# A change to a kernel

A Trainium2 kernel in Tile for eight cores. Each change is traced through the code before it is run; then its result is given, and at the end why.

## The inputs

From the reference program:

~~~python
kernel_name = 'mk_xattn_ffn_d1_seqx_r8_b92c80'
~~~

The reference program's inputs, by name, type and shape, before any split over the cores:

~~~text
x: bfloat16 [64, 64, 256]
ctx_2048: bfloat16 [64, 64, 256]
L0_xattn_Wq: bfloat16 [256, 256]
L0_xattn_Wk: bfloat16 [64, 256]
L0_xattn_Wv: bfloat16 [64, 256]
L0_xattn_Wfc: bfloat16 [256, 256]
L0_xattn_bfc: bfloat16 [256]
L0_ffn_gate_w: bfloat16 [8, 256]
L0_ffn_w1: bfloat16 [8, 256, 352]
L0_ffn_w2: bfloat16 [8, 176, 256]
L0_ffn_sw1: bfloat16 [176, 256]
L0_ffn_sw2: bfloat16 [176, 256]
L0_ffn_sw3: bfloat16 [256, 176]
~~~

## The kernel

This version passes the check below.

~~~python
import contextlib
import numpy as np
import concourse.bass as bass
from concourse import mybir
from concourse.libnrt import logical_to_physical_core_id, PhysicalAddress, get_dma_mask_from_physical
F32 = mybir.dt.float32
BF16 = mybir.dt.bfloat16
U32 = mybir.dt.uint32
ALU = mybir.AluOpType
ACT = mybir.ActivationFunctionType
AX = mybir.AxisListType
ENG = mybir.EngineType
EPS = 1e-5
def input_shard_spec():
    sh = (("core_a", "core_b", "hbm"), None, None)
    return {"x": sh, "ctx_2048": sh}
def kernel(tc, ins, outs):
    nc = tc.nc
    out = outs[0]
    V, S, T, G = nc.vector, nc.scalar, nc.tensor, nc.gpsimd
    p = np.arange(128)
    f32c = np.zeros((128, 16), np.float32)
    for j in range(4):
        f32c[:, j] = ((p % 32) // 8 == j)
    f32c[:, 4:12] = np.arange(8)[None, :]
    f32c_d = nc.inline_tensor(f32c, "f32_c")
    with contextlib.ExitStack() as es:
        cp = es.enter_context(tc.tile_pool(name="cp", bufs=1))
        wp = es.enter_context(tc.tile_pool(name="wp", bufs=1))
        ap_ = es.enter_context(tc.tile_pool(name="ap", bufs=1))
        hp_ = es.enter_context(tc.tile_pool(name="hp", bufs=2))
        ps = es.enter_context(tc.tile_pool(name="ps", bufs=1, space=bass.MemoryType.PSUM))
        def bs(name, shape=(128, 512), dt=F32):
            return ps.tile(list(shape), dt, name=name, tag="s", bufs=5)
        def bm(name, shape=(128, 512), dt=F32):
            return ps.tile(list(shape), dt, name=name, tag="m", bufs=3)
        recv = [ap_.tile([128, 8, 256], BF16, name=f"recv{c}") for c in range(4)]
        xs = ap_.tile([128, 4, 256], BF16, name="xs")
        cs = ap_.tile([128, 4, 256], BF16, name="cs")
        ident = cp.tile([128, 128], BF16, name="ident")
        fc = cp.tile([128, 16], F32, name="fc")
        wq = wp.tile([128, 2, 256], BF16, name="wq")
        wkv = wp.tile([128, 256], BF16, name="wkv")
        wfc = wp.tile([128, 2, 256], BF16, name="wfc")
        bfc = cp.tile([128, 256], BF16, name="bfc")
        gw = wp.tile([8, 256], BF16, name="gw")
        swa = wp.tile([128, 2, 256], BF16, name="swa")
        swb = wp.tile([112, 256], BF16, name="swb")
        sw3 = wp.tile([128, 2, 176], BF16, name="sw3")
        w1 = wp.tile([128, 8, 2, 352], BF16, name="w1")
        w2 = wp.tile([128, 11, 256], BF16, name="w2")
        w1p = wp.tile([128, 2, 2, 11, 8, 16], BF16, name="w1p")
        xv = ins["x"].rearrange("(c b) s d -> (b s) c d", b=2)
        cv = ins["ctx_2048"].rearrange("(c b) s d -> (b s) c d", b=2)
        es.enter_context(tc.manual_schedule(engines={ENG.PE, ENG.Activation, ENG.DVE, ENG.Pool, ENG.SP}))
        def w1_load(e):
            nc.sync.dma_start(out=w1[:, e:e + 2].rearrange("p e k n -> p (e k) n"),
                              in_=ins["L0_ffn_w1"][e:e + 2].rearrange("e (k p) n -> p (e k) n", p=128))
        nhalf = cp.tile([128, 4], F32, name="nhalf")
        avg = cp.tile([128, 128], BF16, name="avg")
        nones = cp.tile([128, 128], BF16, name="nones")
        vbd = ap_.tile([128, 8, 8, 2, 9], BF16, name="vbd")
        hT = ap_.tile([128, 13, 512], BF16, name="hT")
        sw3bT = wp.tile([128, 256], BF16, name="sw3bT")
        nc.sync.dma_start(out=xs[:, 0:2, :], in_=xv[:, 0:2, :])
        nc.scalar.dma_start(out=cs[:, 0:2, :], in_=cv[:, 0:2, :])
        S.preload_act_table(ACT.Exp)
        nc.gpsimd.dma_start(out=wkv[0:64, :], in_=ins["L0_xattn_Wk"][:, :])
        nc.gpsimd.dma_start(out=wkv[64:128, :], in_=ins["L0_xattn_Wv"][:, :])
        G.memset(nhalf[:], -0.5)
        G.memset(ident[:], 0.0)
        G.affine_select(out=ident[:], in_=ident[:], pattern=[[-1, 128]], base=0, channel_multiplier=1,
                        compare_op=ALU.not_equal, fill=1.0)
        nc.gpsimd.dma_start(out=fc[:], in_=f32c_d[:, :])
        nc.gpsimd.dma_start(out=gw[:], in_=ins["L0_ffn_gate_w"][:, :])
        nc.sync.dma_start(out=wq[:], in_=ins["L0_xattn_Wq"].rearrange("(t p) i -> p t i", p=128))
        nc.sync.dma_start(out=xs[:, 2:4, :], in_=xv[:, 2:4, :])
        nc.scalar.dma_start(out=cs[:, 2:4, :], in_=cv[:, 2:4, :])
        nc.sync.dma_start(out=wfc[:], in_=ins["L0_xattn_Wfc"].rearrange("(t p) i -> p t i", p=128))
        for e in range(0, 8, 2):
            w1_load(e)
            if e == 0:
                nc.sync.dma_start(out=bfc[:], in_=ins["L0_xattn_bfc"][:].unsqueeze(0).broadcast_to([128, 256]))
        nc.sync.dma_start(out=swa[:, 0, :], in_=ins["L0_ffn_sw1"][0:128, :])
        nc.sync.dma_start(out=swa[:, 1, :], in_=ins["L0_ffn_sw2"][0:128, :])
        V.memset(hT[:, 12, :], 0.0)
        V.memset(avg[:], 1.0 / 128)
        V.memset(swb[:], 0.0)
        nc.sync.dma_start(out=sw3[:], in_=ins["L0_ffn_sw3"].rearrange("(t p) i -> p t i", p=128))
        nc.sync.dma_start(out=swb[0:48, :], in_=ins["L0_ffn_sw1"][128:176, :])
        nc.sync.dma_start(out=swb[64:112, :], in_=ins["L0_ffn_sw2"][128:176, :])
        for e in range(8):
            nc.sync.dma_start(out=w2[16 * e:16 * e + 16], in_=ins["L0_ffn_w2"][e].rearrange("(t i) h -> i t h", i=16))
        V.memset(vbd[:], 0.0)
        for jp in range(2):
            V.memset(vbd[64 * jp:64 * jp + 64, :, :, jp, 8:9], 1.0)
        if True:
            mv1 = ap_.tile([128, 4, 2], F32, name="mv1")
            mv2 = ap_.tile([128, 4, 2], F32, name="mv2")
            rs1 = ap_.tile([128, 4], F32, name="rs1")
            rs2 = ap_.tile([128, 4], F32, name="rs2")
            def stats(c0, c1, src, mv, rs, joint=True):
                sts = [hp_.tile([128, 6], F32, name="st", bufs=4) for _ in range(c0, c1)]
                for c in range(c0, c1):
                    V.bn_stats(out=sts[c - c0][:], in_=src[:, c, :])
                for c in range(c0, c1):
                    V.bn_aggr(out=mv[:, c, :], in_=sts[c - c0][:])
                ve = hp_.tile([128, c1 - c0], F32, name="ve")
                V.tensor_scalar_add(ve[:], mv[:, c0:c1, 1], EPS)
                if joint:
                    G.tensor_tensor(out=rs[:, c0:c1], in0=ve[:], in1=nhalf[:, 0:c1 - c0], op=ALU.pow)
                else:
                    for c in range(c0, c1):
                        G.tensor_tensor(out=rs[:, c:c + 1], in0=ve[:, c - c0:c - c0 + 1], in1=nhalf[:, 0:1], op=ALU.pow)
            def norm(c, src, dst, mv, rs):
                V.tensor_scalar(out=dst[:, c, :], in0=src[:, c, :], scalar1=mv[:, c, 0:1], scalar2=rs[:, c:c + 1],
                                op0=ALU.subtract, op1=ALU.mult)
            ctxT = ap_.tile([128, 2, 512], BF16, name="ctxT")
            kT = ap_.tile([128, 2, 512], BF16, name="kT")
            km = ap_.tile([128, 2, 8, 4, 64], BF16, name="km")
            xn = ap_.tile([128, 4, 256], BF16, name="xn")
            xnT = ap_.tile([128, 2, 512], BF16, name="xnT")
            xT = ap_.tile([128, 2, 512], BF16, name="xT")
            qT = ap_.tile([128, 2, 512], BF16, name="qT")
            wkT = wp.tile([128, 2, 8, 4, 8], BF16, name="wkT")
            wvT = wp.tile([128, 2, 64], BF16, name="wvT")
            wqT = wp.tile([128, 2, 256], BF16, name="wqT")
            def transp(pt, src, c0, c1):
                for c in range(c0, c1):
                    for k in range(2):
                        T.transpose(pt[:, k, (c - c0) * 128:(c - c0 + 1) * 128],
                                    src[:, c, k * 128:(k + 1) * 128], ident[:])
            def ctx_t(c0, c1):
                n = (c1 - c0) * 128
                pt = bs("pctx", (128, 2, n), BF16)
                transp(pt, cs, c0, c1)
                S.copy(ctxT[:, :, c0 * 128:c1 * 128], pt[:])
            def kproj(c0, c1):
                n = (c1 - c0) * 128
                sl = slice(c0 * 128, c1 * 128)
                pk = bs("pk", (128, 2, n))
                for t in range(2):
                    for k in range(2):
                        T.matmul(pk[:, t, :], lhsT=wkT[:, k, 4 * t:4 * t + 4].rearrange("p a b c -> p (a b c)"),
                                 rhs=ctxT[:, k, sl], start=(k == 0), stop=(k == 1))
                S.copy(kT[:, :, sl], pk[:])
            def kmask(c0, c1):
                sl = slice(c0 * 128, c1 * 128)
                nb = 2 * (c1 - c0)
                for j in range(4):
                    V.tensor_scalar_mul(km[:, :, 2 * c0:2 * c1, j, :],
                                        kT[:, :, sl].rearrange("p t (b q) -> p t b q", b=nb), fc[:, j:j + 1])
            def vproj(c0, c1):
                pv = bm("pv", (128, c1 - c0, 64))
                for c in range(c0, c1):
                    for k in range(2):
                        T.matmul(pv[:, c - c0, :], lhsT=ctxT[:, k, c * 128:(c + 1) * 128],
                                 rhs=wvT[:, k, :], start=(k == 0), stop=(k == 1))
                vv = vbd[:].rearrange("p (c b) g jp e -> p c b g jp e", b=2)
                for b in range(2):
                    for jp in range(2):
                        V.tensor_copy(vv[64 * jp:64 * jp + 64, c0:c1, b, :, jp, 0:8],
                                      pv[64 * b:64 * b + 64].rearrange("p c (g d) -> p c g d", g=8))
            def xn_t(c0, c1):
                n = (c1 - c0) * 128
                pt = bs("pxn", (128, 2, n), BF16)
                transp(pt, xn, c0, c1)
                V.tensor_copy(xnT[:, :, c0 * 128:c1 * 128], pt[:])
            def qproj(c0, c1):
                n = (c1 - c0) * 128
                sl = slice(c0 * 128, c1 * 128)
                pq = bs("pq", (128, 2, n))
                for t in range(2):
                    for k in range(2):
                        T.matmul(pq[:, t, :], lhsT=wqT[:, k, t * 128:(t + 1) * 128], rhs=xnT[:, k, sl],
                                 start=(k == 0), stop=(k == 1))
                S.copy(qT[:, :, sl], pq[:])
            def x_t(c0, c1, eng):
                n = (c1 - c0) * 128
                pt = bm("pxT", (128, 2, n), BF16)
                transp(pt, xs, c0, c1)
                eng(xT[:, :, c0 * 128:c1 * 128], pt[:])
            isq = 1.0 / float(np.sqrt(8.0))
            PT = ap_.tile([128, 4, 4, 2, 2, 2, 64], BF16, name="PT")
            rec = ap_.tile([128, 4, 32], F32, name="rec")
            x2 = ap_.tile([128, 4, 256], F32, name="x2")
            x2n = ap_.tile([128, 4, 256], BF16, name="x2n")
            x2nT = ap_.tile([128, 2, 512], BF16, name="x2nT")
            tl = ap_.tile([128, 4, 8], F32, name="tl")
            wfcT = wp.tile([128, 2, 256], BF16, name="wfcT")
            gT = wp.tile([128, 2, 8], BF16, name="gT")
            bfcT = wp.tile([128, 2, 128], BF16, name="bfcT")
            gwh = wp.tile([128, 2, 8], BF16, name="gwh")
            gwl = wp.tile([128, 2, 8], BF16, name="gwl")
            sgn = wp.tile([128, 8], F32, name="sgn")
            sc = {}
            def scores(units):
                for u in units:
                    sc[u] = bs("sc", (128, 2, 2, 2, 64))
                for t in range(2):
                    for jh in range(2):
                        for b in range(2):
                            for u in units:
                                c, r = divmod(u, 4)
                                tok = c * 128 + b * 64
                                T.matmul(sc[u][:, t, jh, b, :],
                                         lhsT=km[32 * r:32 * r + 32, t, 2 * c + b, 2 * jh:2 * jh + 2, :].rearrange("p j q -> p (j q)"),
                                         rhs=qT[32 * r:32 * r + 32, t, tok:tok + 64], start=True, stop=True)
            def exps(units):
                for u in units:
                    c, r = divmod(u, 4)
                    S.activation(PT[:, c, r].rearrange("p t jh b q -> p (t jh b q)"),
                                 sc[u][:].rearrange("p t jh b q -> p (t jh b q)"), ACT.Exp, scale=isq)
            st_ = {}
            def pvs(c):
                po = bm("po", (128, 8, 2, 2, 9))
                for g in range(8):
                    for jh in range(2):
                        for b in range(2):
                            T.matmul(po[64 * b:64 * b + 64, g, jh], lhsT=PT[:, c, g % 4, g // 4, jh, b, :],
                                     rhs=vbd[:, 2 * c + b, g], start=True, stop=True)
                pov = po[:].rearrange("p g jh jp e -> p (g jh jp) e")
                V.reciprocal(rec[:, c, :], pov[:, :, 8])
                ao = hp_.tile([128, 32, 8], BF16, name="ao")
                V.tensor_tensor(out=ao[:], in0=pov[:, :, 0:8],
                                in1=rec[:, c, :].unsqueeze(2).broadcast_to([128, 32, 8]), op=ALU.mult)
                st_[c] = ao
            aTs = ap_.tile([128, 4, 2, 128], BF16, name="aTs")
            def tail_a(c, eng):
                ao = st_[c]
                pa = bm("pa", (128, 2, 128), BF16)
                for k in range(2):
                    T.transpose(pa[:, k, :], ao[:, 16 * k:16 * k + 16].rearrange("p a d -> p (a d)"), ident[:])
                eng(aTs[:, c], pa[:])
            def tail_b(c):
                px = bm("px", (128, 256))
                T.matmul(px[:], lhsT=avg[:], rhs=bfc[:], start=True, stop=False)
                for k in range(2):
                    T.matmul(px[:], lhsT=aTs[:, c, k, :], rhs=wfcT[:, k, :], start=False, stop=(k == 1))
                V.tensor_tensor(out=x2[:, c, :], in0=px[:], in1=xs[:, c, :], op=ALU.add)
                stats(c, c + 1, x2, mv2, rs2)
            def tail_c(c):
                norm(c, x2, x2n, mv2, rs2)
            def logits(c0, c1):
                pl = bm("pl", (128, 2, 8))
                for c in range(c0, c1):
                    sl = slice(c * 128, (c + 1) * 128)
                    o = pl[:, c - c0, :]
                    for k in range(2):
                        T.matmul(o, lhsT=xT[:, k, sl], rhs=gT[:, k, :], start=(k == 0), stop=False)
                    for k in range(2):
                        T.matmul(o, lhsT=bfcT[:, k, :], rhs=gT[:, k, :], start=False, stop=False)
                    for k in range(2):
                        T.matmul(o, lhsT=aTs[:, c, k, :], rhs=gwl[:, k, :], start=False, stop=False)
                    for k in range(2):
                        T.matmul(o, lhsT=aTs[:, c, k, :], rhs=gwh[:, k, :], start=False, stop=(k == 1))
                for c in range(c0, c1):
                    V.scalar_tensor_tensor(out=tl[:, c, :], in0=sgn[:], scalar=mv2[:, c, 0:1], in1=pl[:, c - c0, :],
                                           op0=ALU.mult, op1=ALU.add)
            def tail2(c, eng):
                p2 = bm("p2", (128, 2, 128), BF16)
                transp(p2, x2n, c, c + 1)
                eng(x2nT[:, :, c * 128:(c + 1) * 128], p2[:])
            mx = ap_.tile([128, 4, 8], F32, name="mx")
            ix = ap_.tile([128, 4, 8], U32, name="ix")
            dd = ap_.tile([128, 4, 8], F32, name="dd")
            th = ap_.tile([128, 4, 8], F32, name="th")
            ee = ap_.tile([128, 4, 8], F32, name="ee")
            zz = ap_.tile([128, 4], F32, name="zz")
            tt = ap_.tile([128, 4], F32, name="tt")
            ixf = ap_.tile([128, 4, 2], F32, name="ixf")
            oh = ap_.tile([128, 2, 4, 8], F32, name="oh")
            cw = ap_.tile([128, 4, 8], F32, name="cw")
            cwx = ap_.tile([128, 4, 8, 16], BF16, name="cwx")
            cwb = ap_.tile([128, 512], BF16, name="cwb")
            def router1(c0, c1):
                n = c1 - c0
                cl = slice(c0, c1)
                for c in range(c0, c1):
                    V.max(mx[:, c, :], tl[:, c, :])
                    V.max_index(ix[:, c, :], mx[:, c, :], tl[:, c, :])
                V.tensor_tensor(out=dd[:, cl], in0=mx[:, cl], in1=mx[:, cl, 0:1].broadcast_to([128, n, 8]),
                                op=ALU.subtract)
                V.tensor_tensor(out=dd[:, cl], in0=dd[:, cl], in1=rs2[:, cl].unsqueeze(2).broadcast_to([128, n, 8]),
                                op=ALU.mult)
                S.activation(th[:, cl], dd[:, cl], ACT.Tanh, scale=0.5)
                V.tensor_copy(ixf[:, cl], ix[:, cl, 0:2])
                for k in range(2):
                    V.tensor_tensor(out=oh[:, k, cl], in0=ixf[:, cl, k:k + 1].broadcast_to([128, n, 8]),
                                    in1=fc[:, 4:12].unsqueeze(1).broadcast_to([128, n, 8]), op=ALU.is_equal)
            def router2(c0, c1):
                n = c1 - c0
                cl = slice(c0, c1)
                V.tensor_scalar(out=ee[:, cl], in0=th[:, cl], scalar1=-1.0, scalar2=1.0, op0=ALU.mult, op1=ALU.add)
                V.reciprocal(ee[:, cl], ee[:, cl])
                V.scalar_tensor_tensor(out=ee[:, cl], in0=th[:, cl], scalar=1.0, in1=ee[:, cl],
                                       op0=ALU.add, op1=ALU.mult)
                V.tensor_reduce(zz[:, cl], ee[:, cl], axis=AX.X, op=ALU.add)
                V.tensor_tensor(out=tt[:, cl], in0=ee[:, cl, 0], in1=ee[:, cl, 1], op=ALU.add)
                V.scalar_tensor_tensor(out=tt[:, cl], in0=zz[:, cl], scalar=1e-20, in1=tt[:, cl],
                                       op0=ALU.mult, op1=ALU.add)
                V.reciprocal(tt[:, cl], tt[:, cl])
                for k in range(2):
                    V.tensor_tensor(out=oh[:, k, cl], in0=oh[:, k, cl], in1=ee[:, cl, k:k + 1].broadcast_to([128, n, 8]),
                                    op=ALU.mult)
                V.tensor_tensor(out=cw[:, cl], in0=oh[:, 0, cl], in1=oh[:, 1, cl], op=ALU.add)
                for c in range(c0, c1):
                    V.tensor_scalar_mul(cwx[:, c], cw[:, c].unsqueeze(2).broadcast_to([128, 8, 16]), tt[:, c:c + 1])
            def router3(c0, c1):
                n = c1 - c0
                pcw = bm("pcw", (128, n * 128), BF16)
                for c in range(c0, c1):
                    T.transpose(pcw[:, (c - c0) * 128:(c - c0 + 1) * 128], cwx[:, c].rearrange("p e i -> p (e i)"), ident[:])
                S.copy(cwb[:, c0 * 128:c1 * 128], pcw[:])
            swaT = wp.tile([128, 2, 2, 128], BF16, name="swaT")
            swbT = wp.tile([128, 2, 112], BF16, name="swbT")
            sw3aT = wp.tile([128, 256], BF16, name="sw3aT")
            def up_mm(dst, t, w, sl):
                for k in range(2):
                    if t < 11:
                        l = w1p[:, k, w, t].rearrange("p e i -> p (e i)")
                    else:
                        l = swaT[:, w, k, :]
                    T.matmul(dst, lhsT=l, rhs=x2nT[:, k, sl], start=(k == 0), stop=(k == 1))
            def up(ts, c0, c1, pool_mul):
                n = (c1 - c0) * 128
                nt = len(ts)
                sl = slice(c0 * 128, c1 * 128)
                gu = bs("gu", (128, 2, nt, n))
                if ts == [12]:
                    for k in range(2):
                        T.matmul(gu[0:112, 0, 0, :], lhsT=swbT[:, k, :], rhs=x2nT[:, k, sl], start=(k == 0), stop=(k == 1))
                    sg = hp_.tile([128, nt, n], BF16, name="sg", bufs=4)
                    S.activation(sg[0:48], gu[0:48, 0], ACT.Silu)
                    V.tensor_tensor(out=hT[0:48, 12, sl], in0=sg[0:48, 0], in1=gu[64:112, 0, 0], op=ALU.mult)
                    return lambda: None
                for w in range(2):
                    for i, t in enumerate(ts):
                        up_mm(gu[:, w, i, :], t, w, sl)
                sg = hp_.tile([128, nt, n], BF16, name="sg", bufs=4)
                S.activation(sg[:], gu[:, 0], ACT.Silu)
                if ts[0] >= 11:
                    V.tensor_tensor(out=hT[:, ts[0], sl].unsqueeze(1), in0=sg[:], in1=gu[:, 1], op=ALU.mult)
                    return lambda: None
                hu = hp_.tile([128, nt, n], BF16, name="hu", bufs=6)
                V.tensor_tensor(out=hu[:], in0=sg[:], in1=gu[:, 1], op=ALU.mult)
                return lambda: mul(ts, sl, nt, n, hu, G if pool_mul else V)
            def mul(ts, sl, nt, n, hu, eng):
                eng.tensor_tensor(out=hT[:, ts[0]:ts[0] + nt, sl], in0=hu[:],
                                  in1=cwb[:, sl].unsqueeze(1).broadcast_to([128, nt, n]), op=ALU.mult)
            def down(py, ci, c, t, first, last):
                sl = slice(c * 128, (c + 1) * 128)
                r = w2[:, t, :] if t < 11 else (sw3aT[:] if t == 11 else sw3bT[:])
                T.matmul(py[:, ci, :], lhsT=hT[:, t, sl], rhs=r, start=first, stop=last)
            ov = out.rearrange("(r c b) s d -> c (b s) r d", r=8, c=4)
            def send(py, ci, c):
                V.tensor_tensor(out=recv[c][:, 0, :], in0=py[:, ci, :], in1=x2[:, c, :], op=ALU.add)
                for arm in tc.SwitchCoreId([ENG.Pool, ENG.SP], n=256):
                    rank = arm.logical % 8
                    if rank == 0:
                        if c == 0:
                            cc.wait_entry_barrier(synchronizes=[r[:] for r in recv])
                        cc.wait_inc(cc.sems[c], inc_total(arm), acquire=[recv[c][:]])
                        nc.sync.dma_start(out=ov[c], in_=recv[c][:])
                    else:
                        dst = PhysicalAddress.from_phys(
                            logical_to_physical_core_id(arm.logical - rank, arm.node_id_4), node_id=arm.node_id_4)
                        cc.remote_dma(recv[c][:, rank, :], recv[c][:, 0, :], remote_sem=cc.sems[c],
                                      pid=dst.pnc, routing_id=dst.rid,
                                      dma_engine_mask=get_dma_mask_from_physical(arm.pa.phys, dst.phys))
            def w1_perm(e, k):
                G.tensor_copy(w1p[:, k, :, :, e, :],
                              w1[:, e, k, :].rearrange("p (w t i) -> p w t i", w=2, t=11))
            def gate_weights():
                pg = bm("pg", (128, 2, 8 + 128), BF16)
                for k in range(2):
                    T.transpose(pg[:, k, 0:8], gw[:, k * 128:(k + 1) * 128], ident[0:8, 0:8])
                for k in range(2):
                    T.transpose(pg[:, k, 8:136], bfc[:, k * 128:(k + 1) * 128], ident[:])
                V.tensor_copy(gT[:], pg[:, :, 0:8])
                V.tensor_copy(bfcT[:], pg[:, :, 8:136])
            def gate_fold():
                pgw = bm("pgw", (128, 3, 8))
                for k in range(2):
                    for o in range(2):
                        T.matmul(pgw[:, k, :], lhsT=wfc[:, o, k * 128:(k + 1) * 128], rhs=gT[:, o, :],
                                 start=(o == 0), stop=(o == 1))
                for k in range(2):
                    T.matmul(pgw[:, 2, :], lhsT=nones[:], rhs=gT[:, k, :], start=(k == 0), stop=(k == 1))
                V.tensor_copy(gwh[:], pgw[:, 0:2, :])
                V.tensor_copy(sgn[:], pgw[:, 2, :])
                V.tensor_tensor(out=gwl[:], in0=pgw[:, 0:2, :], in1=gwh[:], op=ALU.subtract)
            def wT4(dst, src, name, eng):
                pt = bs(name, (128, 2, 256), BF16)
                for o in range(2):
                    for k in range(2):
                        T.transpose(pt[:, k, o * 128:(o + 1) * 128], src[:, o, k * 128:(k + 1) * 128], ident[:])
                eng(dst, pt[:])
            def perms(lo, hi):
                for i in range(lo, hi):
                    w1_perm(i // 2, i % 2)
            junk = bm("junk")
            for _ in range(6):
                T.matmul(junk[:], lhsT=avg[:], rhs=hT[:, 12, :], start=True, stop=True)
            stats(0, 2, xs, mv1, rs1, joint=False)
            ctx_t(0, 2)
            pkv = bm("pkv", (128, 2, 128), BF16)
            for k in range(2):
                T.transpose(pkv[:, k, :], wkv[:, k * 128:(k + 1) * 128], ident[:])
            for k in range(2):
                V.tensor_copy(wkT[:, k], pkv[:, k, 0:64].rearrange("p (g d) -> p g d", g=8)
                              .unsqueeze(2).broadcast_to([128, 8, 4, 8]))
            wT4(wqT[:], wq, "pwq", S.copy)
            kproj(0, 1)
            norm(0, xs, xn, mv1, rs1)
            norm(1, xs, xn, mv1, rs1)
            xn_t(0, 1)
            stats(2, 4, xs, mv1, rs1)
            kmask(0, 1)
            kproj(1, 2)
            qproj(0, 1)
            xn_t(1, 2)
            ctx_t(2, 4)
            kmask(1, 2)
            scores([0, 1, 2, 3])
            norm(2, xs, xn, mv1, rs1)
            norm(3, xs, xn, mv1, rs1)
            perms(0, 16)
            exps([0])
            qproj(1, 2)
            exps([1])
            kproj(2, 4)
            V.tensor_copy(wvT[:], pkv[:, :, 64:128])
            exps([2])
            xn_t(2, 4)
            scores([4, 5])
            exps([3])
            vproj(0, 2)
            qproj(2, 4)
            scores([6])
            exps([4])
            pvs(0)
            kmask(2, 4)
            scores([7])
            exps([5])
            tail_a(0, V.tensor_copy)
            wT4(wfcT[:], wfc, "pwf", V.tensor_copy)
            scores([8])
            exps([6])
            tail_b(0)
            scores([9, 10])
            exps([7, 8])
            gate_weights()
            pvs(1)
            scores([11])
            exps([9])
            tail_c(0)
            tail_a(1, V.tensor_copy)
            scores([12])
            tail2(0, V.tensor_copy)
            exps([10, 11])
            tail_b(1)
            scores([13, 14])
            exps([12, 13])
            V.memset(nones[:], -1.0)
            x_t(0, 2, V.tensor_copy)
            scores([15])
            gate_fold()
            tail_c(1)
            vproj(2, 4)
            tail2(1, V.tensor_copy)
            exps([14, 15])
            cc = es.enter_context(tc.collective(
                replica_groups=[list(range(8))], shared_outs=[r[:] for r in recv], sems=4))
            S.preload_act_table(ACT.Silu)
            A = (0, 2)
            muls = {}
            oA = list(range(13))
            def down_A(t):
                for ci in range(2):
                    down(pyA, ci, ci, t, t == 0 and ci == 0, t == 12 and ci == 1)
            logits(0, 2)
            muls[0] = up([0], *A, True)
            router1(0, 2)
            muls[1] = up([1], *A, True)
            pvs(2)
            muls[2] = up([2], *A, True)
            router2(0, 2)
            pvs(3)
            muls[3] = up([3], *A, True)
            tail_a(2, S.copy)
            router3(0, 2)
            muls[0]()
            muls[1]()
            muls[2]()
            V.memset(sw3bT[:], 0.0)
            muls[4] = up([4], *A, True)
            tail_a(3, S.copy)
            muls[3]()
            tail_b(2)
            muls[5] = up([5], *A, True)
            muls[4]()
            tail_c(2)
            muls[6] = up([6], *A, True)
            tail_b(3)
            muls[5]()
            tail2(2, S.copy)
            muls[7] = up([7], *A, True)
            muls[6]()
            tail_c(3)
            pyA = bm("pyA", (128, 2, 256))
            down_A(0)
            down_A(1)
            pw1 = bm("pw1", (128, 512), BF16)
            for w in range(2):
                for k in range(2):
                    T.transpose(pw1[:, w * 256 + k * 128:w * 256 + k * 128 + 128], swa[:, w, k * 128:(k + 1) * 128], ident[:])
            S.copy(swaT[:].rearrange("p w k o -> p (w k o)"), pw1[:])
            muls[8] = up([8], *A, True)
            muls[7]()
            tail2(3, S.copy)
            down_A(2)
            down_A(3)
            pw2 = bm("pw2", (128, 2, 112), BF16)
            for k in range(2):
                T.transpose(pw2[:, k, :], swb[:, k * 128:(k + 1) * 128], ident[0:112, 0:112])
            S.copy(swbT[:], pw2[:])
            muls[9] = up([9], *A, True)
            muls[8]()
            down_A(4)
            x_t(2, 4, S.copy)
            muls[10] = up([10], *A, False)
            muls[9]()
            muls[10]()
            down_A(5)
            pw3 = bm("pw3", (128, 2, 256), BF16)
            for t in range(2):
                T.transpose(pw3[:, 0, t * 128:(t + 1) * 128], sw3[:, t, 0:128], ident[:])
                T.transpose(pw3[0:48, 1, t * 128:(t + 1) * 128], sw3[:, t, 128:176], ident[:])
            S.copy(sw3aT[:], pw3[:, 0, :])
            S.copy(sw3bT[0:48], pw3[0:48, 1, :])
            up([11], *A, False)
            logits(2, 4)
            down_A(6)
            up([12], *A, False)
            router1(2, 4)
            B = (2, 3)
            C = (3, 4)
            pairs = [[11], [12], [0, 1], [2, 3], [4, 5], [6, 7], [8, 9], [10]]
            od = [11, 12] + list(range(11))
            up([11], *B, False)
            down_A(7)
            router2(2, 4)
            up([12], *B, False)
            down_A(8)
            m = up([0, 1], *B, True)
            down_A(9)
            m2 = up([2, 3], *B, False)
            router3(2, 4)
            m()
            m2()
            down_A(10)
            for ci in range(2):
                for t in (11, 12):
                    down(pyA, ci, ci, t, False, t == 12 and ci == 1)
            for ci in range(2):
                send(pyA, ci, ci)
            pyB = bm("pyB", (128, 1, 256))
            db = od[:]
            def down_B(n):
                for _ in range(n):
                    if db:
                        t = db.pop(0)
                        down(pyB, 0, 2, t, t == od[0], t == od[-1])
            m = up([4, 5], *B, True)
            m()
            down_B(2)
            m = up([6, 7], *B, False)
            m()
            down_B(2)
            m = up([8, 9], *B, True)
            m()
            down_B(2)
            m = up([10], *B, False)
            m()
            down_B(1)
            for i, pr in enumerate(pairs):
                m = up(pr, *C, i in (2, 4))
                m()
                down_B(2)
                if i == 5:
                    down_B(13)
                    send(pyB, 0, 2)
            pyC = bm("pyC", (128, 1, 256))
            for t in od:
                down(pyC, 0, 3, t, t == od[0], t == od[-1])
            send(pyC, 0, 3)
def inc_total(arm):
    base = arm.logical - arm.logical % 8
    d = logical_to_physical_core_id(base, arm.node_id_4)
    n = 0
    for r in range(1, 8):
        s = logical_to_physical_core_id(base + r, arm.node_id_4)
        n += bin(get_dma_mask_from_physical(s, d)).count("1")
    return n
~~~

## The check

Each version is built for the chip and then run in the instruction-level simulator with its race detector on. The run must end, and the outputs must be finite and agree with the reference within bounds. A version can fail by a data race, a semaphore race, a deadlock, NaN or inf, wrong values, a read of memory that it has not written, or a refusal by the build. The simulator fills memory that was never written with NaN and refuses most reads of bytes that still belong to an earlier tile. Tile gives a tile its slot at its first write; tiles of one tag take their slots in the order in which the code first writes them, while other ready work may be reordered; a deadlock over slots is found when the kernel is built. The race detector takes semaphore waits and drains, with what follows from them, as order. Queue order serves between TensorE's matmuls and transposes, except in the row-tile case below; on another engine it does not order a compute instruction's write after an earlier compute instruction's read, whatever the distance. It also counts as data races, when nothing orders them, two engines on one PSUM bank and 32-partition quadrant, reads included; two matmuls from different row tiles of one tiling mode into one bank and quadrant; and two Pool instructions in which different Q7 cores both read or both write the same 16 partitions, the cores being counted from each operand's start partition. A wait on an engine's compute instruction covers its earlier compute instructions. Most reads of SBUF or PSUM bytes last written under another tensor's name are refused, padding included.

## Change 1, to the kernel above

~~~diff
--- before.py
+++ after.py
@@ -31,9 +31,11 @@
         hp_ = es.enter_context(tc.tile_pool(name="hp", bufs=2))
         ps = es.enter_context(tc.tile_pool(name="ps", bufs=1, space=bass.MemoryType.PSUM))
         def bs(name, shape=(128, 512), dt=F32):
-            return ps.tile(list(shape), dt, name=name, tag="s", bufs=5)
+            return ps.tile(list(shape), dt, name=name, tag="s", bufs=4)
         def bm(name, shape=(128, 512), dt=F32):
             return ps.tile(list(shape), dt, name=name, tag="m", bufs=3)
+        def bj(name, shape=(128, 512), dt=F32):
+            return ps.tile(list(shape), dt, name=name, tag="j", bufs=1)
         recv = [ap_.tile([128, 8, 256], BF16, name=f"recv{c}") for c in range(4)]
         xs = ap_.tile([128, 4, 256], BF16, name="xs")
         cs = ap_.tile([128, 4, 256], BF16, name="cs")
@@ -99,12 +101,13 @@
             mv2 = ap_.tile([128, 4, 2], F32, name="mv2")
             rs1 = ap_.tile([128, 4], F32, name="rs1")
             rs2 = ap_.tile([128, 4], F32, name="rs2")
-            def stats(c0, c1, src, mv, rs, joint=True):
-                sts = [hp_.tile([128, 6], F32, name="st", bufs=4) for _ in range(c0, c1)]
-                for c in range(c0, c1):
-                    V.bn_stats(out=sts[c - c0][:], in_=src[:, c, :])
-                for c in range(c0, c1):
-                    V.bn_aggr(out=mv[:, c, :], in_=sts[c - c0][:])
+            sts = {}
+            def bn(c, src):
+                sts[c] = hp_.tile([128, 6], F32, name="st", bufs=4)
+                V.bn_stats(out=sts[c][:], in_=src[:, c, :])
+            def rstd(c0, c1, mv, rs, joint=True):
+                for c in range(c0, c1):
+                    V.bn_aggr(out=mv[:, c, :], in_=sts[c][:])
                 ve = hp_.tile([128, c1 - c0], F32, name="ve")
                 V.tensor_scalar_add(ve[:], mv[:, c0:c1, 1], EPS)
                 if joint:
@@ -138,7 +141,7 @@
             def kproj(c0, c1):
                 n = (c1 - c0) * 128
                 sl = slice(c0 * 128, c1 * 128)
-                pk = bs("pk", (128, 2, n))
+                pk = (bm if c0 > 1 else bs)("pk", (128, 2, n))
                 for t in range(2):
                     for k in range(2):
                         T.matmul(pk[:, t, :], lhsT=wkT[:, k, 4 * t:4 * t + 4].rearrange("p a b c -> p (a b c)"),
@@ -163,13 +166,13 @@
                                       pv[64 * b:64 * b + 64].rearrange("p c (g d) -> p c g d", g=8))
             def xn_t(c0, c1):
                 n = (c1 - c0) * 128
-                pt = bs("pxn", (128, 2, n), BF16)
+                pt = (bm if c0 > 1 else bs)("pxn", (128, 2, n), BF16)
                 transp(pt, xn, c0, c1)
                 V.tensor_copy(xnT[:, :, c0 * 128:c1 * 128], pt[:])
             def qproj(c0, c1):
                 n = (c1 - c0) * 128
                 sl = slice(c0 * 128, c1 * 128)
-                pq = bs("pq", (128, 2, n))
+                pq = (bm if c0 > 0 else bs)("pq", (128, 2, n))
                 for t in range(2):
                     for k in range(2):
                         T.matmul(pq[:, t, :], lhsT=wqT[:, k, t * 128:(t + 1) * 128], rhs=xnT[:, k, sl],
@@ -238,7 +241,8 @@
                 for k in range(2):
                     T.matmul(px[:], lhsT=aTs[:, c, k, :], rhs=wfcT[:, k, :], start=False, stop=(k == 1))
                 V.tensor_tensor(out=x2[:, c, :], in0=px[:], in1=xs[:, c, :], op=ALU.add)
-                stats(c, c + 1, x2, mv2, rs2)
+                bn(c, x2)
+                rstd(c, c + 1, mv2, rs2)
             def tail_c(c):
                 norm(c, x2, x2n, mv2, rs2)
             def logits(c0, c1):
@@ -268,42 +272,43 @@
             ee = ap_.tile([128, 4, 8], F32, name="ee")
             zz = ap_.tile([128, 4], F32, name="zz")
             tt = ap_.tile([128, 4], F32, name="tt")
-            ixf = ap_.tile([128, 4, 2], F32, name="ixf")
             oh = ap_.tile([128, 2, 4, 8], F32, name="oh")
             cw = ap_.tile([128, 4, 8], F32, name="cw")
             cwx = ap_.tile([128, 4, 8, 16], BF16, name="cwx")
             cwb = ap_.tile([128, 512], BF16, name="cwb")
+            msk = ap_.tile([128, 4, 8], F32, name="msk")
             def router1(c0, c1):
                 n = c1 - c0
                 cl = slice(c0, c1)
                 for c in range(c0, c1):
                     V.max(mx[:, c, :], tl[:, c, :])
+                for c in range(c0, c1):
                     V.max_index(ix[:, c, :], mx[:, c, :], tl[:, c, :])
-                V.tensor_tensor(out=dd[:, cl], in0=mx[:, cl], in1=mx[:, cl, 0:1].broadcast_to([128, n, 8]),
+                V.tensor_tensor(out=dd[:, cl], in0=tl[:, cl], in1=mx[:, cl, 0:1].broadcast_to([128, n, 8]),
                                 op=ALU.subtract)
+                for k in range(2):
+                    V.tensor_tensor(out=oh[:, k, cl], in0=ix[:, cl, k:k + 1].broadcast_to([128, n, 8]),
+                                    in1=fc[:, 4:12].unsqueeze(1).broadcast_to([128, n, 8]), op=ALU.is_equal)
                 V.tensor_tensor(out=dd[:, cl], in0=dd[:, cl], in1=rs2[:, cl].unsqueeze(2).broadcast_to([128, n, 8]),
                                 op=ALU.mult)
                 S.activation(th[:, cl], dd[:, cl], ACT.Tanh, scale=0.5)
-                V.tensor_copy(ixf[:, cl], ix[:, cl, 0:2])
-                for k in range(2):
-                    V.tensor_tensor(out=oh[:, k, cl], in0=ixf[:, cl, k:k + 1].broadcast_to([128, n, 8]),
-                                    in1=fc[:, 4:12].unsqueeze(1).broadcast_to([128, n, 8]), op=ALU.is_equal)
-            def router2(c0, c1):
-                n = c1 - c0
+                V.tensor_tensor(out=msk[:, cl], in0=oh[:, 0, cl], in1=oh[:, 1, cl], op=ALU.add)
+            def router2a(c0, c1):
                 cl = slice(c0, c1)
                 V.tensor_scalar(out=ee[:, cl], in0=th[:, cl], scalar1=-1.0, scalar2=1.0, op0=ALU.mult, op1=ALU.add)
                 V.reciprocal(ee[:, cl], ee[:, cl])
                 V.scalar_tensor_tensor(out=ee[:, cl], in0=th[:, cl], scalar=1.0, in1=ee[:, cl],
                                        op0=ALU.add, op1=ALU.mult)
+            def router2b(c0, c1):
+                cl = slice(c0, c1)
+                V.tensor_tensor(out=cw[:, cl], in0=ee[:, cl], in1=msk[:, cl], op=ALU.mult)
                 V.tensor_reduce(zz[:, cl], ee[:, cl], axis=AX.X, op=ALU.add)
-                V.tensor_tensor(out=tt[:, cl], in0=ee[:, cl, 0], in1=ee[:, cl, 1], op=ALU.add)
+                V.tensor_reduce(tt[:, cl], cw[:, cl], axis=AX.X, op=ALU.add)
+            def router2c(c0, c1):
+                cl = slice(c0, c1)
                 V.scalar_tensor_tensor(out=tt[:, cl], in0=zz[:, cl], scalar=1e-20, in1=tt[:, cl],
                                        op0=ALU.mult, op1=ALU.add)
                 V.reciprocal(tt[:, cl], tt[:, cl])
-                for k in range(2):
-                    V.tensor_tensor(out=oh[:, k, cl], in0=oh[:, k, cl], in1=ee[:, cl, k:k + 1].broadcast_to([128, n, 8]),
-                                    op=ALU.mult)
-                V.tensor_tensor(out=cw[:, cl], in0=oh[:, 0, cl], in1=oh[:, 1, cl], op=ALU.add)
                 for c in range(c0, c1):
                     V.tensor_scalar_mul(cwx[:, c], cw[:, c].unsqueeze(2).broadcast_to([128, 8, 16]), tt[:, c:c + 1])
             def router3(c0, c1):
@@ -391,7 +396,7 @@
                 V.tensor_copy(sgn[:], pgw[:, 2, :])
                 V.tensor_tensor(out=gwl[:], in0=pgw[:, 0:2, :], in1=gwh[:], op=ALU.subtract)
             def wT4(dst, src, name, eng):
-                pt = bs(name, (128, 2, 256), BF16)
+                pt = bm(name, (128, 2, 256), BF16)
                 for o in range(2):
                     for k in range(2):
                         T.transpose(pt[:, k, o * 128:(o + 1) * 128], src[:, o, k * 128:(k + 1) * 128], ident[:])
@@ -399,10 +404,14 @@
             def perms(lo, hi):
                 for i in range(lo, hi):
                     w1_perm(i // 2, i % 2)
-            junk = bm("junk")
-            for _ in range(6):
-                T.matmul(junk[:], lhsT=avg[:], rhs=hT[:, 12, :], start=True, stop=True)
-            stats(0, 2, xs, mv1, rs1, joint=False)
+            junk = bj("junk")
+            def warm(n, w=256):
+                for _ in range(n):
+                    T.matmul(junk[:, 0:w], lhsT=avg[:], rhs=hT[:, 12, 0:w], start=True, stop=True)
+            warm(6, 512)
+            bn(0, xs)
+            bn(1, xs)
+            rstd(0, 2, mv1, rs1, joint=False)
             ctx_t(0, 2)
             pkv = bm("pkv", (128, 2, 128), BF16)
             for k in range(2):
@@ -415,61 +424,67 @@
             norm(0, xs, xn, mv1, rs1)
             norm(1, xs, xn, mv1, rs1)
             xn_t(0, 1)
-            stats(2, 4, xs, mv1, rs1)
             kmask(0, 1)
             kproj(1, 2)
             qproj(0, 1)
             xn_t(1, 2)
             ctx_t(2, 4)
+            warm(1)
+            scores([0, 1])
+            scores([2, 3])
             kmask(1, 2)
-            scores([0, 1, 2, 3])
-            norm(2, xs, xn, mv1, rs1)
-            norm(3, xs, xn, mv1, rs1)
-            perms(0, 16)
             exps([0])
             qproj(1, 2)
+            bn(2, xs)
+            bn(3, xs)
+            rstd(2, 4, mv1, rs1)
+            perms(0, 16)
             exps([1])
             kproj(2, 4)
             V.tensor_copy(wvT[:], pkv[:, :, 64:128])
+            scores([4, 5])
             exps([2])
+            vproj(0, 2)
+            norm(2, xs, xn, mv1, rs1)
+            norm(3, xs, xn, mv1, rs1)
+            exps([3])
+            scores([6, 7])
+            warm(1)
             xn_t(2, 4)
-            scores([4, 5])
-            exps([3])
-            vproj(0, 2)
             qproj(2, 4)
-            scores([6])
-            exps([4])
+            exps([4, 5])
             pvs(0)
             kmask(2, 4)
-            scores([7])
-            exps([5])
+            warm(1)
+            scores([8, 9])
+            exps([6, 7])
+            wT4(wfcT[:], wfc, "pwf", V.tensor_copy)
+            warm(1)
             tail_a(0, V.tensor_copy)
-            wT4(wfcT[:], wfc, "pwf", V.tensor_copy)
-            scores([8])
-            exps([6])
+            scores([10, 11])
+            exps([8, 9])
+            pvs(1)
             tail_b(0)
-            scores([9, 10])
-            exps([7, 8])
+            warm(1)
+            scores([12, 13])
+            exps([10, 11])
             gate_weights()
-            pvs(1)
-            scores([11])
-            exps([9])
+            tail_a(1, V.tensor_copy)
+            warm(2)
             tail_c(0)
-            tail_a(1, V.tensor_copy)
-            scores([12])
+            scores([14, 15])
+            x_t(0, 2, V.tensor_copy)
+            V.memset(nones[:], -1.0)
+            tail_b(1)
+            exps([12, 13])
+            gate_fold()
             tail2(0, V.tensor_copy)
-            exps([10, 11])
-            tail_b(1)
-            scores([13, 14])
-            exps([12, 13])
-            V.memset(nones[:], -1.0)
-            x_t(0, 2, V.tensor_copy)
-            scores([15])
-            gate_fold()
+            warm(2)
             tail_c(1)
+            logits(0, 2)
+            exps([14, 15])
+            tail2(1, V.tensor_copy)
             vproj(2, 4)
-            tail2(1, V.tensor_copy)
-            exps([14, 15])
             cc = es.enter_context(tc.collective(
                 replica_groups=[list(range(8))], shared_outs=[r[:] for r in recv], sems=4))
             S.preload_act_table(ACT.Silu)
@@ -479,36 +494,37 @@
             def down_A(t):
                 for ci in range(2):
                     down(pyA, ci, ci, t, t == 0 and ci == 0, t == 12 and ci == 1)
-            logits(0, 2)
+            router1(0, 2)
             muls[0] = up([0], *A, True)
-            router1(0, 2)
+            router2a(0, 2)
             muls[1] = up([1], *A, True)
+            router2b(0, 2)
+            muls[2] = up([2], *A, True)
+            router2c(0, 2)
             pvs(2)
-            muls[2] = up([2], *A, True)
-            router2(0, 2)
-            pvs(3)
             muls[3] = up([3], *A, True)
-            tail_a(2, S.copy)
             router3(0, 2)
             muls[0]()
             muls[1]()
             muls[2]()
+            tail_a(2, S.copy)
             V.memset(sw3bT[:], 0.0)
             muls[4] = up([4], *A, True)
-            tail_a(3, S.copy)
+            pvs(3)
             muls[3]()
             tail_b(2)
             muls[5] = up([5], *A, True)
             muls[4]()
             tail_c(2)
+            tail_a(3, S.copy)
             muls[6] = up([6], *A, True)
+            muls[5]()
             tail_b(3)
-            muls[5]()
             tail2(2, S.copy)
             muls[7] = up([7], *A, True)
             muls[6]()
             tail_c(3)
-            pyA = bm("pyA", (128, 2, 256))
+            pyA = bj("pyA", (128, 2, 256))
             down_A(0)
             down_A(1)
             pw1 = bm("pw1", (128, 512), BF16)
@@ -533,6 +549,7 @@
             muls[9]()
             muls[10]()
             down_A(5)
+            logits(2, 4)
             pw3 = bm("pw3", (128, 2, 256), BF16)
             for t in range(2):
                 T.transpose(pw3[:, 0, t * 128:(t + 1) * 128], sw3[:, t, 0:128], ident[:])
@@ -540,18 +557,19 @@
             S.copy(sw3aT[:], pw3[:, 0, :])
             S.copy(sw3bT[0:48], pw3[0:48, 1, :])
             up([11], *A, False)
-            logits(2, 4)
+            router1(2, 4)
             down_A(6)
             up([12], *A, False)
-            router1(2, 4)
+            router2a(2, 4)
+            down_A(7)
             B = (2, 3)
             C = (3, 4)
             pairs = [[11], [12], [0, 1], [2, 3], [4, 5], [6, 7], [8, 9], [10]]
             od = [11, 12] + list(range(11))
             up([11], *B, False)
-            down_A(7)
-            router2(2, 4)
+            router2b(2, 4)
             up([12], *B, False)
+            router2c(2, 4)
             down_A(8)
             m = up([0, 1], *B, True)
             down_A(9)
~~~

### Trace

1. Hunks in order.
 - Tag "s" goes from 5 to 4 buffers; a new PSUM tag "j" gets 1.
 - `stats` is split into `bn` and `rstd`, with a dict `sts`.
 - `pk` and `pxn` for c0 > 1, `pq` for c0 > 0, and `wT4` move from "s" to "m".
 - `tail_b` calls `bn` then `rstd`.
 - The router drops `ixf`, adds `msk`, takes `dd` from `tl`, and splits `router2` into a, b and c.
 - `junk` and `pyA` move from "m" to "j"; `warm` adds matmuls.
 - The attention sequence is reordered; `logits(0, 2)` and `logits(2, 4)` come earlier.
 - `pvs`, `tail_a`, router parts and `down_A(7)` move in the FFN part.

2. PSUM space. Each tag pads to one bank: 4 + 3 + 1 = 8 banks, as 5 + 3 before. The largest moved tiles are `pk` and `pq` (128, 2, 256) F32, 2048 bytes, one bank. `pwq`, `pwf` and `pxn` are BF16, at most 1024 bytes. All fit.

3. Does "s" with four slots still get its slots in order? First writes are `pctx(0,2)`, `pk(0,1)`, `pxn(0,1)`, `pk(1,2)`, `pq(0,1)`, `pxn(1,2)`, `pctx(2,4)`. Each has its single reader coded in the same helper, so at the fifth, `pq(0,1)`, the reader of `pctx(0,2)` is already queued. Then sc0..sc3 take four slots after `S.copy` of `pctx(2,4)`. sc4 and sc5 follow `exps([0])` and `exps([1])`. sc6 and sc7 follow `exps([2])` and `exps([3])`; sc8 and sc9 follow `exps([4, 5])`; sc10 and sc11 follow `exps([6, 7])`; sc14 and sc15 follow `exps([10, 11])`. The first `gu` comes after `exps([14, 15])`. Never more than four are unreleased in code order.

4. Does "m" block? `pkv` lives until `V.tensor_copy(wvT[:], pkv[:, :, 64:128])`. During it `pwq`, `pq(1,2)` and `pk(2,4)` are first written; `pkv` holds one slot, and the other two serve these in turn, each with its `S.copy` in the helper. `pv(0,2)` comes after the `wvT` copy. From there each "m" tile is read in its own helper, save `pw1`, `pw2` and `pw3`, read by `S.copy` coded right after their transposes, and `pyB` and `pyC`, read in `send`. Late `pyB` and then `pyC` stay open over the C part. `pyB` is read by `send(pyB, 0, 2)` at i == 5, and `pw*`, `pl` and `pcw` are finished before `pyB` opens. The count closes.

5. Does "j" cycle? `junk` is written by `warm` up to `warm(2)` before `tail_c(1)`; the closure uses one tile. `pyA` is first written at `down_A(0)`, after the last warm call. Nothing reads `junk`, and both writers are TensorE full-row matmuls, for which queue order serves. `pyA` with one slot has no successor. No cycle.

6. Are warm's operands written? `avg` and `hT[:, 12, :]` are memset on VectorE before. `up([12])` overwrites `hT[0:48, 12]` much later; Tile orders that write after the earlier TensorE reads. The matmuls go to the bank of tag "j", where no other engine meets them: VectorE reads that bank only in `send(pyA, ...)`, after `pyA`'s matmuls, which come later on TensorE.

7. Row tiles: `scores` puts row tile 32r of unit u into `sc[u]` only. Reuse of a slot by a later unit, such as sc6 after one of sc0..sc3 was freed, waits for the ScalarE exp that read it, which in turn waited for its matmuls. Ordered.

8. Do the reordered producers still precede their readers? `scores([0, 1])` and `scores([2, 3])` sit before `kmask(1, 2)`, but c = 0 reads `km` blocks 0 and 1, from `kmask(0, 1)`, and `qT` 0:128 from `qproj(0, 1)`. Units 4..7 read blocks 2 and 3 and `qT` 128:256: `kmask(1, 2)` and `qproj(1, 2)` come first. Units 8 on follow `qproj(2, 4)` and `kmask(2, 4)`. `norm(2)` follows `rstd(2, 4, ...)`, whose Pool pow stands before `perms(0, 16)` on Pool. `pvs(0)` follows `exps([3])` and `vproj(0, 2)`; `pvs(1)` follows `exps([6, 7])`; `pvs(2)` follows `vproj(2, 4)`.

9. `tail_b(0)` needs `wfcT`: `wT4(wfcT[:], ...)` is before it. `gate_fold` needs `gT` and `nones`: `gate_weights()` and the memset are before it. `logits(0, 2)` needs `xT`, `gwl`, `gwh`, `sgn`, `aTs` 0 and 1, and `mv2` 0 and 1: `x_t(0, 2)`, `gate_fold()` and `tail_b(1)` all precede it. `logits(2, 4)` follows `x_t(2, 4, S.copy)` and `tail_b(3)`. No read of unwritten bytes.

10. `sts`: `bn(0)`, `bn(1)`, `bn(2)`, `bn(3)` take four "st" slots; `bn(0, x2)` then waits for the `bn_aggr` of the first, already coded. `ao` has two buffers: `pvs(2)` follows `tail_a(0)` and `pvs(3)` follows `tail_a(1)`. `hu` has six and at most four are open before `muls[0]()`. All close.

11. Is the router arithmetic the same? `mx` is the sorted form of the eight logits, so `dd` from `tl` holds the same values in expert order. `ee = (1 + th)/(1 - th)` is exp(dd), 1 for the best. `zz` sums all eight either way. Masked `cw = ee * msk` and its sum replace `ee0 + ee1`; `msk` is 1 at the two chosen experts. `cwx` multiplies by 1/`tt` as before. The values agree up to fp32 rounding.

12. Is U32 `ix` legal as `in0` beside F32 `fc`? The Trainium skill says VectorE computes in fp32 and converts integer operands, exact below 2^24; indices 0..7 are exact. `is_equal` is a compare, not a raw-bit operation. Operands are in SBUF at partition 0. Whether the builder rejects mixed input dtypes is not shown; the same stream conversion served the `ixf` copy.

13. Writers of `msk`, `th`, `ee`, `cw`, `tt`: `router1` writes `msk` and `th`, `router2a` writes `ee`, `router2b` writes `cw`, `zz` and `tt`, `router2c` rewrites `tt` and writes `cwx`; every call pair (0,2) and (2,4) appears in that order before `router3`. ScalarE's Tanh is issued after the Silu preload, as before.

14. `down_A` runs for 0..10 once each: 7 is moved, not doubled. `muls[7]()` is long before it. `t == 0 and ci == 0` still starts the bank, and the 11, 12 loop still ends it. Sends, barrier and semaphore totals are untouched.

15. Weighing: no cycle over slots, no missing writer and no altered value was found. The riskiest new access is the U32 `ix` in `is_equal`, closed by the engine's conversion to fp32; next is the four-slot "s" tag, closed by the exps placed before each pair of scores. The forecast is a pass.

Verdict before the run: it passes the check (chance of passing: 87 in 100).

### Result

The version passed the check.

## Why change 1 passed

A near version deadlocked:

~~~text
concourse.bass_interp.DeadlockException: Deadlock detected!
Tile pxn_421 (needed by I-422, InstMatmult from kernel.py::134) is waiting for a slot of tag 's' of pool 'ps' (bufs=4); all of that tag's slots are held by sc_371, sc_372, sc_402, sc_403.
If the tiles on a line above must be live at the same time, raise bufs= for their tag or give some of them another tag.
Core 0, ins I-423, InstMatmult from kernel.py::134 deadlocked waiting for instruction I-422, InstMatmult from kernel.py::134 to start in instruction I-423
Core 0, ins I-424, InstMatmult from kernel.py::134 deadlocked waiting for instruction I-422, InstMatmult from kernel.py::134 to start in instruction I-424
[cut]
~~~

From that version to this one:

~~~diff
--- before.py
+++ after.py
@@ -142,5 +142,5 @@
                 n = (c1 - c0) * 128
                 sl = slice(c0 * 128, c1 * 128)
-                pk = bs("pk", (128, 2, n))
+                pk = (bm if c0 > 1 else bs)("pk", (128, 2, n))
                 for t in range(2):
                     for k in range(2):
@@ -167,5 +167,5 @@
             def xn_t(c0, c1):
                 n = (c1 - c0) * 128
-                pt = bs("pxn", (128, 2, n), BF16)
+                pt = (bm if c0 > 1 else bs)("pxn", (128, 2, n), BF16)
                 transp(pt, xn, c0, c1)
                 V.tensor_copy(xnT[:, :, c0 * 128:c1 * 128], pt[:])
@@ -173,5 +173,5 @@
                 n = (c1 - c0) * 128
                 sl = slice(c0 * 128, c1 * 128)
-                pq = bs("pq", (128, 2, n))
+                pq = (bm if c0 > 0 else bs)("pq", (128, 2, n))
                 for t in range(2):
                     for k in range(2):
@@ -397,5 +397,5 @@
                 V.tensor_tensor(out=gwl[:], in0=pgw[:, 0:2, :], in1=gwh[:], op=ALU.subtract)
             def wT4(dst, src, name, eng):
-                pt = bs(name, (128, 2, 256), BF16)
+                pt = bm(name, (128, 2, 256), BF16)
                 for o in range(2):
                     for k in range(2):
~~~

The tight spot is `xn_t(2, 4)`. It stands after `scores([4, 5])` and `scores([6, 7])`, while `exps([4, 5])` stands later. So all four slots of tag "s" hold scores that are not yet read.

In the near version `pxn` also came from "s". The message says that `pxn_421` waits for a slot of "s" (bufs=4) held by `sc_371`, `sc_372`, `sc_402` and `sc_403`. By code order these are units 4 to 7, the last four scores first written before `pxn`. ScalarE frees these in `exps([4, 5])` and `exps([6, 7])`, but its code order, under `manual_schedule`, puts `S.copy(qT[:, :, sl], pq[:])` of `qproj(2, 4)` first. That copy needs matmuls on `xnT`, which `pxn` must fill. Hence the cycle: `pxn` needs the exps, the exps stand behind the copy, and the copy needs `pxn`.

Here `(bm if c0 > 1 else bs)("pxn", ...)` takes "m", and `(bm if c0 > 0 else bs)("pq", ...)` does the same for `pq`, which would have met the same full tag (not run). "m" has room: `pkv` was last read by the `wvT` copy, `pq` of `qproj(1, 2)` and `pk` of `kproj(2, 4)` each by its own `S.copy`, and `pv` by the copies in `vproj(0, 2)`, all coded earlier.

That slots are given at the first write, in code order, comes from the check's text; that a score keeps its slot until its exp has read it fits the message, which lists the four unread scores as holders.

On a chip. No chip run of this version is shown, and a pass in the simulator leaves that open.

The trace in hindsight. The forecast was right. Steps 3 and 4 decided it, by counting slots with each score's exp placed before its slot is reused. They did not name the place that the near run exposes: `pxn` and `pq` of chunks 2 and 3, first written while scores 4 to 7 fill "s". Step 4 covers both only by "each "m" tile is read in its own helper", and step 15 credits the exps alone, though the move to "m" is also needed.

Step 4 is false in "Late `pyB` and then `pyC` stay open over the C part": `pyC` is first written after the loop over `pairs`, so only `pyB` is open in it, up to `send(pyB, 0, 2)` at i == 5.

Step 12 left open whether the builder takes U32 beside F32 in `is_equal`; the pass settles that for the build and the simulator.

To carry over. When a PSUM tag loses a slot, list at each first write which tiles of that tag still lack a coded reader, and check whether that reader stands on its engine behind something that needs the new tile.
